# A change to a kernel

A Trainium2 kernel in raw Bass. Each change is traced through the code before it is run; then its result is given, and at the end why.

## The inputs

From the reference program:

~~~python
kernel_name = 'mk_dlrm_tower_d1_rec_r8_031a1e'
~~~

The reference program's inputs, by name, type and shape:

~~~text
dense_ctx: float32 [1024, 16]
ids: int32 [1024, 16]
tbl_0: float32 [1000, 256]
tbl_1: float32 [1250, 256]
tbl_2: float32 [1250, 256]
tbl_3: float32 [1000, 256]
tbl_4: float32 [1000, 256]
tbl_5: float32 [1000, 256]
tbl_6: float32 [1250, 256]
tbl_7: float32 [12500, 256]
tbl_8: float32 [1000, 256]
tbl_9: float32 [1250, 256]
tbl_10: float32 [12500, 256]
tbl_11: float32 [1250, 256]
tbl_12: float32 [12500, 256]
tbl_13: float32 [12500, 256]
tbl_14: float32 [12500, 256]
tbl_15: float32 [12500, 256]
W_top1: float32 [64, 512]
b_top1: float32 [512]
W_top2: float32 [512, 256]
b_top2: float32 [256]
W_top3: float32 [256, 1]
L0_rec_Ws: float32 [3, 16, 256]
L0_rec_bs: float32 [3, 16]
~~~

## The kernel

This version passes the check below. Lines that stand in the diff are not repeated here, as marked.

~~~python
from contextlib import ExitStack
import concourse.bass as bass
from concourse import mybir
# ... lines 4 to 10 stand in the diff
B = 1024
F = 16
E = 256
HALVES = E // P
FE = HALVES * P
TILES = B // P
STEPS = F // 2
LAYERS = 3
CTX = 16
H_IN = LAYERS * F + CTX
# ... lines 21 to 44 stand in the diff
            return ctx.enter_context(nc.sbuf_tensor(name, shape, dt))
        def ps(name, shape, dt=F32):
            return ctx.enter_context(nc.psum_tensor(name, shape, dt))
        def sem(name):
            return ctx.enter_context(nc.semaphore(name))
        idx = sb("idx", [P, 2, F], I32)
        rows = sb("rows", [P, F, E])
        xt = sb("xt", [P, 2, F, FE])
# ... lines 53 to 72 stand in the diff
        w2 = sb("w2", [P, H1 // P, H2])
        h_t = sb("h_t", [H_IN, P])
        hid1 = sb("hid1", [P, H1 // P, P])
# ... lines 76 to 83 stand in the diff
        weights_loaded = sem("weights_loaded")
# ... lines 85 to 102 stand in the diff
        y_summed = sem("y_summed")
        h_turned = sem("h_turned")
        h_copied = sem("h_copied")
        hid1_ready = sem("hid1_ready")
        hid1_relued = sem("hid1_relued")
        hid2_ready = sem("hid2_ready")
        hid2_relued = sem("hid2_relued")
        score_ready = sem("score_ready")
        score_copied = sem("score_copied")
        out_written = sem("out_written")
        ids_t = ids.rearrange("(t p) f -> t p f", p=P)
        ctx_t = dense_ctx.rearrange("(t p) c -> t p c", p=P)
        def need(eng, semaphore, value):
            if not isinstance(value, int) or value > 0:
# ... lines 117 to 135 stand in the diff
        @block.sync
        def _(sp):
            sp.dma_start(idx[:, 0, :], ids_t[0]).then_inc(idx_loaded[0], 16)
            sp.dma_start(idx[:, 1, :], ids_t[1]).then_inc(idx_loaded[1], 16)
            sp.dma_start(w_rows[:, :], Ws.rearrange("l o e -> (l o) e")).then_inc(weights_loaded, 16)
            sp.dma_start(vec_rows[0:4, :], b_top1.rearrange("(c p) -> c p", p=P)).then_inc(weights_loaded, 16)
            sp.dma_start(vec_rows[4:6, :], b_top2.rearrange("(c p) -> c p", p=P)).then_inc(weights_loaded, 16)
            sp.dma_start(vec_rows[6:8, :], W_top3.rearrange("(c p) o -> c (p o)", p=P)).then_inc(weights_loaded, 16)
            sp.dma_start(bias_all[:, :], bs.rearrange("l o -> (l o)").partition_broadcast(P)).then_inc(weights_loaded, 16)
            sp.dma_start(w1[:, :], W_top1).then_inc(weights_loaded, 16)
            sp.dma_start(w2[:, :, :], W_top2.rearrange("(c p) n -> p c n", p=P)).then_inc(weights_loaded, 16)
            sp.dma_start(h[:, 0, LAYERS * F:H_IN], ctx_t[0]).then_inc(ctx_loaded[0], 16)
            sp.dma_start(h[:, 1, LAYERS * F:H_IN], ctx_t[1]).then_inc(ctx_loaded[1], 16)
            def tile(t, parity):
                sp.wait_ge(turned, STEPS * t + STEPS)
                sp.dma_start(idx[:, parity, :], ids_t[t + 2]).then_inc(idx_loaded[parity], 16)
                sp.wait_ge(h_turned, t + 1)
                sp.dma_start(h[:, parity, LAYERS * F:H_IN], ctx_t[t + 2]).then_inc(ctx_loaded[parity], 16)
            with sp.Fori(0, TILES // 2 - 1) as pair:
                tile(2 * pair, 0)
                tile(2 * pair + 1, 1)
            sp.wait_ge(score_copied, TILES)
            sp.dma_start(out.rearrange("b o -> o b"), score[:, :]).then_inc(out_written, 16)
            sp.wait_ge(out_written, 16)
        @block.gpsimd
        def _(pool):
            pool.memset(ident[:, :], 0.0).then_inc(zeroed, 1)
            pool.wait_ge(zeroed, 1)
            pool.affine_select(out=ident[:, :], in_=ident[:, :], compare_op=ALU.not_equal, fill=1.0,
                               base=0, pattern=[[-1, P]], channel_multiplier=1).then_inc(ident_ready, 1)
            def gather(parity, j):
                for f in (2 * j, 2 * j + 1):
                    pool.indirect_dma_start(
                        out=rows[:, f, :], out_offset=None, in_=tables[f],
                        in_offset=bass.IndirectOffsetOnAxis(ap=idx[:, parity, f:f + 1], axis=0),
                    ).then_inc(rows_landed[j], 16)
            def multiply(t, parity, j):
                n = POOL_G[j]
                new_x = xt[:, parity, 2 * j:2 * j + 2, :]
                old_x = xt[:, parity, 0:n, :]
                out_ = prod[:, SLOT[j]:SLOT[j] + MAIN[j], :].rearrange("p (f g) e -> p f g e", f=2)[:, :, 0:n, :]
                if n == 1:
                    pool.tensor_tensor(out_[:, :, 0, :], old_x.to_broadcast([P, 2, FE]), new_x,
                                       ALU.mult).then_inc(pool_mult, 1)
                else:
                    pool.tensor_tensor(out_, old_x.unsqueeze(1).to_broadcast([P, 2, n, FE]),
                                       new_x.unsqueeze(2).to_broadcast([P, 2, n, FE]),
                                       ALU.mult).then_inc(pool_mult, 1)
            def tile(t, parity):
                gathered = 0
                for j in range(STEPS):
                    if POOL_G[j]:
                        if gathered == 0 and not is_last(t):
                            pool.wait_ge(idx_loaded[1 - parity], loads(t + 1, 1 - parity))
                        pool.wait_ge(copied, STEPS * t + j + 1)
                        free_slots(pool, t, j)
                        multiply(t, parity, j)
                        if not is_last(t):
                            for g in range(gathered, j + 1):
# ... lines 195 to 201 stand in the diff
            pool.wait_ge(idx_loaded[0], 16)
            for j in range(STEPS):
                gather(0, j)
# ... lines 205 to 250 stand in the diff
            def copy_score(t):
# ... lines 252 to 326 stand in the diff
                out_ = prod[:, SLOT[j]:SLOT[j] + MAIN[j], :].rearrange("p (f g) e -> p f g e", f=2)[:, :, g0:g1, :]
# ... lines 328 to 386 stand in the diff
        @block.tensor
        def _(pe):
            pe.wait_ge(weights_loaded, 16 * 7)
            pe.wait_ge(ident_ready, 1)
            for half in range(HALVES):
                pe.transpose(mlp[:, half * 64:half * 64 + LAYERS * F], w_rows[:, half * P:(half + 1) * P],
                             ident[0:LAYERS * F, 0:LAYERS * F])
# ... lines 394 to 453 stand in the diff
                for c in range(H1 // P):
                    last = pe.matmul(mlp[:, c * P:(c + 1) * P], w1[:, c * P:(c + 1) * P], h_t[:, :],
                                     start=True, stop=True)
                last.then_inc(hid1_ready, 1)
            def top2(t):
                pe.wait_ge(hid1_relued, t + 1)
                for m in range(H2 // P):
                    for c in range(H1 // P):
                        last = pe.matmul(mlp[:, m * P:(m + 1) * P], w2[:, c, m * P:(m + 1) * P], hid1[:, c, :],
                                         start=(c == 0), stop=(c == H1 // P - 1))
                last.then_inc(hid2_ready, 1)
            def top3(t):
                pe.wait_ge(hid2_relued, t + 1)
                for c in range(H2 // P):
                    last = pe.matmul(mlp[0:1, 0:P], vec[:, 6 + c:7 + c], hid2[:, c, :],
# ... lines 469 to 497 stand in the diff
_TABLES = [f"tbl_{f}" for f in range(F)]
_INS = ["dense_ctx", "ids", *_TABLES, "W_top1", "b_top1", "W_top2", "b_top2", "W_top3", "L0_rec_Ws", "L0_rec_bs"]
def kernel(**inputs):
    import numpy as np
    import concourse.bacc as bacc
    from concourse.bass_utils import run_bass_kernel_spmd
    nc = bacc.Bacc("TRN2", target_bir_lowering=False, num_devices=1)
    arrays, args = {}, {}
    for name in _INS:
        a = np.ascontiguousarray(inputs[name])
        arrays[f"in_{name}"] = a
        args[name] = nc.dram_tensor(f"in_{name}", a.shape, mybir.dt.from_np(a.dtype), kind="ExternalInput").ap()
    out = nc.dram_tensor("out", (B, 1), F32, kind="ExternalOutput").ap()
    build(nc, args["dense_ctx"], args["ids"], [args[n] for n in _TABLES], args["W_top1"], args["b_top1"],
          args["W_top2"], args["b_top2"], args["W_top3"], args["L0_rec_Ws"], args["L0_rec_bs"], out)
    r = run_bass_kernel_spmd(nc, [arrays], core_ids=[0])
    return r.results[0]["out"]
~~~

## The check

Each version is built for the chip and then run in the instruction-level simulator with its race detector on. The run must end, and the outputs must be finite and agree with the reference within bounds. A version can fail by a data race, a semaphore race, a deadlock, NaN or inf, wrong values, a read of memory that it has not written, or a refusal by the build. The simulator fills memory that was never written with NaN and refuses most reads of bytes that still belong to an earlier tile.

## Change 1, to the kernel above

~~~diff
--- before.py
+++ after.py
@@ -4,7 +4,6 @@
 ALU = mybir.AluOpType
 ACT = mybir.ActivationFunctionType
 F32 = mybir.dt.float32
-BF16 = mybir.dt.bfloat16
 I32 = mybir.dt.int32
 AX_X = mybir.AxisListType.X
 P = 128
@@ -21,24 +20,33 @@
 H1 = 512
 H2 = 256
 MAIN = [4 * j for j in range(STEPS)]
-FIRST_PAIR = [2 * j + sum(MAIN[:j]) for j in range(STEPS)]
-ODD_PAIR = 2 * STEPS + sum(MAIN)
-PAIRS = ODD_PAIR + STEPS
-BANK = 32
-BANKS = -(-PAIRS // BANK)
-BANK_PAIRS = [min(BANK, PAIRS - BANK * k) for k in range(BANKS)]
-RING = sum(MAIN[:6])
-SLOT = [sum(MAIN[:j]) if j < 6 else sum(MAIN[6:j]) for j in range(STEPS)]
+RING = sum(MAIN[:STEPS - 1])
+SLOT = [sum(MAIN[:j]) if j < STEPS - 1 else 0 for j in range(STEPS)]
+GROUP = 4
+GROUP_SLOT = [SLOT[j] + GROUP * i for j in range(STEPS) for i in range(MAIN[j] // GROUP)]
+ROUNDS = len(GROUP_SLOT) // 4
+ROUND_STEP = [min(j for j in range(STEPS) if sum(MAIN[:j + 1]) >= 4 * GROUP * (r + 1)) for r in range(ROUNDS)]
+DIAG_ROUND = ROUNDS
+ODD_ROUND = ROUNDS + 1
+N_ROUND = ROUNDS + 2
+BANKS = 5
+BANK_ROUND = [1, 3, 5, DIAG_ROUND, ODD_ROUND]
+BANK_COLS = [GROUP * P] * 4 + [2 * P]
+SUM_SLOTS = sum(BANK_COLS) // P
 POOL_G = [0, 0, 1, 1, 2, 2, 3, 3]
 N_DVE = STEPS - 1
 N_POOL = sum(g > 0 for g in POOL_G) + 1
 XBANKS = 4
-SIGNAL_PAIRS = sorted({n - 1 for n in FIRST_PAIR[1:] + [ODD_PAIR, PAIRS] + [BANK * (k + 1) for k in range(BANKS - 1)]})
-USED = [SIGNAL_PAIRS.index(n - 1) + 1 for n in FIRST_PAIR[1:] + [ODD_PAIR, PAIRS]]
-FULL = [SIGNAL_PAIRS.index(min(BANK * (k + 1), PAIRS) - 1) + 1 for k in range(BANKS)]
-N_USED = len(SIGNAL_PAIRS)
+ACC_OF_BANK = [0, 1, 1, 0, 1]
+ACC_OF_PT = 0
+SETUP_STEPS = 10
 def pool_done(j):
     return sum(g > 0 for g in POOL_G[:j + 1])
+def last_round(slots):
+    groups = [i for i, s in enumerate(GROUP_SLOT) if s in slots]
+    return max(i for i in groups if i < (sum(MAIN[:STEPS - 1]) // GROUP)) // 4
+def last_round_any(slots):
+    return max(i for i, s in enumerate(GROUP_SLOT) if s in slots) // 4
 def build(nc, dense_ctx, ids, tables, W_top1, b_top1, W_top2, b_top2, W_top3, Ws, bs, out):
     with ExitStack() as ctx:
         def sb(name, shape, dt=F32):
@@ -53,20 +61,22 @@
         prod = sb("prod", [P, RING, FE])
         diag = sb("diag", [P, F, FE])
         odd = sb("odd", [P, STEPS, FE])
-        relu0 = sb("relu0", [P, 2, BANK * F])
-        part0 = sb("part0", [P, BANKS, F])
-        y = sb("y", [P, 2, F // 2, F * F])
+        relu0 = sb("relu0", [P, SUM_SLOTS, P])
+        pt = sb("pt", [P, GROUP * P])
+        y = sb("y", [P, 2, F // 4, F // 2, 4 * F])
         h = sb("h", [P, 2, P])
         ident = sb("ident", [P, P])
-        ones_bf = sb("ones_bf", [P, P], BF16)
+        fold = sb("fold", [P, F])
+        second = sb("second", [P, 1])
         w_rows = sb("w_rows", [LAYERS * F, E])
-        w0 = sb("w0", [P, HALVES, F])
-        w0_half = sb("w0_half", [P, HALVES, F])
+        w0 = sb("w0", [P, HALVES, 2, 2 * F])
+        w0_half = sb("w0_half", [P, HALVES, 2 * F])
         w12 = sb("w12", [P, HALVES, 2 * F])
         bias_all = sb("bias_all", [P, LAYERS * F])
-        bias_rest = sb("bias_rest", [P, 2, F])
-        bias_part = sb("bias_part", [P, 3, F], BF16)
-        bias_mat = sb("bias_mat", [P, PAIRS, F], BF16)
+        bias_masked = sb("bias_masked", [P, F])
+        bias0 = sb("bias0", [P, 1])
+        bias0_2nd = sb("bias0_2nd", [P, 1])
+        bias_bank = sb("bias_bank", [P, 3])
         vec_rows = sb("vec_rows", [8, P])
         vec = sb("vec", [P, 8])
         w1 = sb("w1", [H_IN, H1])
@@ -76,8 +86,8 @@
         hid2 = sb("hid2", [P, H2 // P, P])
         score = sb("score", [1, B])
         x_ps = [ps(f"x_ps{i}", [P, 2, FE]) for i in range(XBANKS)]
-        acc = [ps(f"acc{i}", [P, BANK * F]) for i in range(2)]
-        p_ps = ps("p_ps", [P, 2, F, F])
+        acc = [ps(f"acc{i}", [P, GROUP * P]) for i in range(2)]
+        p_ps = ps("p_ps", [P, F // 4, 2, F, 4])
         mlp = ps("mlp", [P, H1])
         idx_loaded = [sem(f"idx_loaded{i}") for i in range(2)]
         ctx_loaded = [sem(f"ctx_loaded{i}") for i in range(2)]
@@ -85,18 +95,19 @@
         rows_landed = [sem(f"rows_landed{j}") for j in range(STEPS)]
         zeroed = sem("zeroed")
         ident_ready = sem("ident_ready")
-        ones_ready = sem("ones_ready")
         setup_turned = sem("setup_turned")
         setup_copied = sem("setup_copied")
-        bias_step = sem("bias_step")
+        setup_step = sem("setup_step")
         turned = sem("turned")
         copied = sem("copied")
         squared = sem("squared")
         dve_mult = sem("dve_mult")
         pool_mult = sem("pool_mult")
-        pairs_done = sem("pairs_done")
-        acc_relued = sem("acc_relued")
-        bank_summed = sem("bank_summed")
+        rounds_done = sem("rounds_done")
+        projected = sem("projected")
+        relued = sem("relued")
+        pt_copied = sem("pt_copied")
+        z0_summed = sem("z0_summed")
         z0_ready = sem("z0_ready")
         p_ready = sem("p_ready")
         y_ready = sem("y_ready")
@@ -117,19 +128,24 @@
                 eng.wait_ge(semaphore, value)
         def over_tiles(eng, tile):
             tile(0, 0)
-            with eng.Fori(0, TILES // 2 - 1) as pair:
-                tile(2 * pair + 1, 1)
+            tile(1, 1)
+            with eng.Fori(0, TILES // 2 - 2) as pair:
                 tile(2 * pair + 2, 0)
+                tile(2 * pair + 3, 1)
+            tile(TILES - 2, 0)
             tile(TILES - 1, 1)
         def loads(t, parity):
             return 8 * (t - parity) + 16
         def free_slots(eng, t, j):
-            if j >= 6:
-                eng.wait_ge(pairs_done, N_USED * t + (USED[3] if j == 6 else USED[5]))
-            else:
-                need(eng, pairs_done, N_USED * (t - 1) + (USED[6] if j < 4 else USED[7]))
+            slots = range(SLOT[j], SLOT[j] + MAIN[j])
+            if j == STEPS - 1:
+                eng.wait_ge(rounds_done, N_ROUND * t + last_round(slots) + 1)
+            elif not is_first(t):
+                eng.wait_ge(rounds_done, N_ROUND * (t - 1) + last_round_any(slots) + 1)
         def is_first(t):
             return isinstance(t, int) and t == 0
+        def has_before(t, n):
+            return not isinstance(t, int) or t >= n
         def is_last(t):
             return isinstance(t, int) and t == TILES - 1
         block = ctx.enter_context(nc.Block())
@@ -195,7 +211,7 @@
                                 gather(1 - parity, g)
                             gathered = j + 1
                 pool.wait_ge(copied, STEPS * t + STEPS)
-                need(pool, pairs_done, N_USED * t)
+                need(pool, rounds_done, N_ROUND * t)
                 by_pair = xt[:, parity, :, :].rearrange("p (j two) e -> p j two e", two=2)
                 pool.tensor_tensor(odd[:, :, :], by_pair[:, :, 0, :], by_pair[:, :, 1, :],
                                    ALU.mult).then_inc(pool_mult, 1)
@@ -205,46 +221,56 @@
             over_tiles(pool, tile)
         @block.scalar
         def _(act):
+            act.wait_ge(setup_step, 2)
             act.wait_ge(setup_turned, 1)
             for half in range(HALVES):
-                act.copy(w0[:, half, :], mlp[:, half * 64:half * 64 + F])
-                act.mul(w0_half[:, half, :], mlp[:, half * 64:half * 64 + F], 0.5)
-                act.copy(w12[:, half, :], mlp[:, half * 64 + F:half * 64 + 3 * F])
+                turned_w = mlp[:, half * 64:half * 64 + LAYERS * F]
+                act.copy(w0[:, half, 0, 0:F], turned_w[:, 0:F])
+                act.copy(w0[:, half, 1, F:2 * F], turned_w[:, 0:F])
+                act.mul(w0_half[:, half, F:2 * F], turned_w[:, 0:F], 0.5)
+                act.copy(w12[:, half, :], turned_w[:, F:3 * F])
             act.copy(vec[:, :], mlp[:, P:P + 8]).then_inc(setup_copied, 1)
             def features(t, parity, j):
                 act.wait_ge(turned, STEPS * t + j + 1)
-                if j == 0 and not is_first(t) and not (isinstance(t, int) and t == 1):
-                    act.wait_ge(p_ready, t - 1)
+                if j == 0 and has_before(t, 2):
+                    act.wait_ge(projected, t - 1)
+                    act.wait_ge(pool_mult, N_POOL * (t - 1))
                 act.copy(xt[:, parity, 2 * j:2 * j + 2, :], x_ps[j % XBANKS][:, :, :]).then_inc(copied, 1)
-                if not is_first(t):
-                    act.wait_ge(pairs_done, N_USED * (t - 1) + USED[j])
-                act.activation(diag[:, 2 * j:2 * j + 2, :], x_ps[j % XBANKS][:, :, :], ACT.Square).then_inc(squared, 1)
-            def relu_bank(t, parity, k):
-                act.wait_ge(pairs_done, N_USED * t + FULL[k])
-                need(act, bank_summed, BANKS * t + k - 1)
-                n = BANK_PAIRS[k] * F
-                act.activation(relu0[:, (BANKS * parity + k) % 2, 0:n], acc[(BANKS * parity + k) % 2][:, 0:n],
-                               ACT.Relu, scale=2.0).then_inc(acc_relued, 1)
+            def squares(t, parity, q):
+                if q == 0:
+                    need(act, rounds_done, N_ROUND * (t - 1) + DIAG_ROUND + 1 if has_before(t, 1) else 0)
+                act.wait_ge(copied, STEPS * t + 2 * q + 2)
+                act.activation(diag[:, 4 * q:4 * q + 4, :], xt[:, parity, 4 * q:4 * q + 4, :],
+                               ACT.Square).then_inc(squared, 1)
+            def relu_bank(t, k):
+                act.wait_ge(rounds_done, N_ROUND * t + BANK_ROUND[k] + 1)
+                if k == 0 and has_before(t, 1):
+                    act.wait_ge(z0_summed, t)
+                n = BANK_COLS[k] // P
+                act.activation(relu0[:, GROUP * k:GROUP * k + n, :].rearrange("p n b -> p (n b)"),
+                               acc[ACC_OF_BANK[k]][:, 0:BANK_COLS[k]], ACT.Relu,
+                               bias=bias_bank[:, max(k - 2, 0):max(k - 2, 0) + 1], scale=2.0).then_inc(relued, 1)
+            def copy_pt(t):
+                act.wait_ge(projected, t + 1)
+                need(act, p_ready, t)
+                act.copy(pt[:, :], acc[ACC_OF_PT][:, :]).then_inc(pt_copied, 1)
             def sum_layer(t, parity, layer, half):
                 act.wait_ge(y_ready, 4 * t + 2 * (layer - 1) + half + 1)
                 for i in range(F // 2):
                     o = layer * F + half * (F // 2) + i
-                    last = act.activation(y[:, half, i, :], y[:, half, i, :], ACT.Relu,
+                    last = act.activation(y[:, half, :, i, :], y[:, half, :, i, :], ACT.Relu,
                                           bias=bias_all[:, o:o + 1], accum_out=h[:, parity, o:o + 1])
                 last.then_inc(y_summed, 1)
             def copy_h(t):
                 act.wait_ge(h_turned, t + 1)
-                need(act, hid1_ready, t)
                 act.copy(h_t[:, :], mlp[0:H_IN, 0:P]).then_inc(h_copied, 1)
             def relu_hid1(t):
                 act.wait_ge(hid1_ready, t + 1)
-                need(act, hid2_ready, t)
                 for c in range(H1 // P):
                     last = act.activation(hid1[:, c, :], mlp[:, c * P:(c + 1) * P], ACT.Relu, bias=vec[:, c:c + 1])
                 last.then_inc(hid1_relued, 1)
             def relu_hid2(t):
                 act.wait_ge(hid2_ready, t + 1)
-                need(act, score_ready, t)
                 for c in range(H2 // P):
                     last = act.activation(hid2[:, c, :], mlp[:, c * P:(c + 1) * P], ACT.Relu, bias=vec[:, 4 + c:5 + c])
                 last.then_inc(hid2_relued, 1)
@@ -252,75 +278,78 @@
                 act.wait_ge(score_ready, t + 1)
                 act.copy(score[:, bass.ts(t, P)], mlp[0:1, 0:P]).then_inc(score_copied, 1)
             def tile(t, parity):
-                first = is_first(t)
-                second = isinstance(t, int) and t == 1
                 for j in range(STEPS):
                     if j + 3 < STEPS:
                         features(t, parity, j + 3)
                     elif not is_last(t):
                         features(t + 1, 1 - parity, j + 3 - STEPS)
-                    if not first:
+                    if has_before(t, 1):
                         if j == 0:
-                            relu_bank(t - 1, 1 - parity, 3)
-                            relu_bank(t - 1, 1 - parity, 4)
+                            relu_bank(t - 1, 3)
+                            relu_bank(t - 1, 4)
                         if j == 3:
                             sum_layer(t - 1, 1 - parity, 1, 0)
                         if j == 4:
                             sum_layer(t - 1, 1 - parity, 1, 1)
+                        if j == 7:
+                            sum_layer(t - 1, 1 - parity, 2, 0)
+                    if has_before(t, 2):
+                        if j == 2:
+                            copy_h(t - 2)
+                        if j == 3:
+                            relu_hid1(t - 2)
+                        if j == 4:
+                            relu_hid2(t - 2)
+                        if j == 5:
+                            copy_score(t - 2)
+                    if 3 <= j <= 6:
+                        squares(t, parity, j - 3)
                     if j == 5:
-                        relu_bank(t, parity, 0)
-                    if j == 6:
-                        relu_bank(t, parity, 1)
+                        relu_bank(t, 0)
                     if j == 7:
-                        relu_bank(t, parity, 2)
-                        if not first:
-                            sum_layer(t - 1, 1 - parity, 2, 0)
+                        relu_bank(t, 1)
+                        copy_pt(t)
+                        relu_bank(t, 2)
+                        if has_before(t, 1):
                             sum_layer(t - 1, 1 - parity, 2, 1)
-                if not first:
-                    copy_h(t - 1)
-                    relu_hid1(t - 1)
-                    relu_hid2(t - 1)
-                    copy_score(t - 1)
             for j in range(3):
                 features(0, 0, j)
+            act.wait_ge(setup_step, SETUP_STEPS)
             over_tiles(act, tile)
             t = TILES - 1
-            relu_bank(t, 1, 3)
-            relu_bank(t, 1, 4)
+            relu_bank(t, 3)
+            relu_bank(t, 4)
+            for step in (copy_h, relu_hid1, relu_hid2, copy_score):
+                step(t - 1)
             for layer in (1, 2):
                 for half in range(2):
                     sum_layer(t, 1, layer, half)
-            copy_h(t)
-            relu_hid1(t)
-            relu_hid2(t)
-            copy_score(t)
+            for step in (copy_h, relu_hid1, relu_hid2, copy_score):
+                step(t)
         @block.vector
         def _(dve):
+            dve.memset(w0[:, :, :, :], 0.0).then_inc(setup_step, 1)
+            dve.memset(w0_half[:, :, :], 0.0).then_inc(setup_step, 1)
             dve.memset(h[:, :, H_IN:P], 0.0)
-            dve.memset(ones_bf[:, :], 1.0).then_inc(ones_ready, 1)
-            dve.memset(bias_mat[:, :, :], 0.0).then_inc(bias_step, 1)
+            steps = [2]
+            def link(instruction):
+                instruction.then_inc(setup_step, 1)
+                steps[0] += 1
+                dve.wait_ge(setup_step, steps[0])
+            dve.wait_ge(ident_ready, 1)
             dve.wait_ge(weights_loaded, 16 * 7)
-            steps = [1]
-            def link(instruction):
-                instruction.then_inc(bias_step, 1)
-                steps[0] += 1
-                dve.wait_ge(bias_step, steps[0])
-            link(dve.tensor_copy(bias_part[:, 0, :], bias_all[:, 0:F]))
-            link(dve.tensor_tensor(bias_rest[:, 0, :], bias_all[:, 0:F], bias_part[:, 0, :], ALU.subtract))
-            link(dve.tensor_copy(bias_part[:, 1, :], bias_rest[:, 0, :]))
-            link(dve.tensor_tensor(bias_rest[:, 1, :], bias_rest[:, 0, :], bias_part[:, 1, :], ALU.subtract))
-            link(dve.tensor_copy(bias_part[:, 2, :], bias_rest[:, 1, :]))
-            for i in range(3):
-                row = slice(32 * i, 32 * i + 1)
-                part = bias_part[row, i:i + 1, :]
-                link(dve.tensor_copy(bias_mat[row, :, :], part.to_broadcast([1, PAIRS, F])))
-                for j in range(STEPS):
-                    last = dve.tensor_scalar(bias_mat[row, FIRST_PAIR[j]:FIRST_PAIR[j] + 2, :],
-                                             part.to_broadcast([1, 2, F]), 0.5, None, ALU.mult)
-                link(last)
+            link(dve.tensor_reduce(fold[:, :], ident[:, :].rearrange("p (k o) -> p o k", o=F), AX_X, ALU.add))
+            link(dve.tensor_reduce(second[:, :], ident[:, :].rearrange("p (k o) -> p k o", o=2 * F)[:, :, F:2 * F],
+                                   mybir.AxisListType.XY, ALU.add))
+            link(dve.tensor_tensor(bias_masked[:, :], fold[:, :], bias_all[:, 0:F], ALU.mult))
+            link(dve.tensor_reduce(bias0[:, :], bias_masked[:, :], AX_X, ALU.add))
+            link(dve.tensor_tensor(bias0_2nd[:, :], bias0[:, :], second[:, :], ALU.mult))
+            link(dve.tensor_scalar(bias_bank[:, 0:1], bias0[:, :], 2.0, None, ALU.mult))
+            link(dve.tensor_tensor(bias_bank[:, 1:2], bias_bank[:, 0:1], bias0_2nd[:, :], ALU.subtract))
+            link(dve.tensor_tensor(bias_bank[:, 2:3], bias_bank[:, 1:2], bias0_2nd[:, :], ALU.subtract))
+            assert steps[0] == SETUP_STEPS
             def multiply(t, parity, j):
                 dve.wait_ge(copied, STEPS * t + j + 1)
-                dve.wait_ge(squared, STEPS * t + j + 1)
                 free_slots(dve, t, j)
                 g0, g1 = POOL_G[j], 2 * j
                 n = g1 - g0
@@ -328,59 +357,41 @@
                 a = xt[:, parity, g0:g1, :].unsqueeze(1).to_broadcast([P, 2, n, FE])
                 b = x_ps[j % XBANKS][:, :, :].unsqueeze(2).to_broadcast([P, 2, n, FE])
                 dve.tensor_tensor(out_, a, b, ALU.mult).then_inc(dve_mult, 1)
-            def sum_bank(t, parity, k):
-                dve.wait_ge(acc_relued, BANKS * t + k + 1)
-                n = BANK_PAIRS[k]
-                dve.tensor_reduce(part0[:, k, :],
-                                  relu0[:, (BANKS * parity + k) % 2, 0:n * F].rearrange("p (n o) -> p o n", o=F),
-                                  AX_X, ALU.add).then_inc(bank_summed, 1)
-            def sum_layer0(t, parity):
-                dve.wait_ge(bank_summed, BANKS * (t + 1))
+            def copy_z0(t, parity):
+                dve.wait_ge(z0_summed, t + 1)
                 dve.wait_ge(ctx_loaded[parity], loads(t, parity))
-                dve.tensor_reduce(h[:, parity, 0:F], part0[:, :, :].rearrange("p k o -> p o k"),
-                                  AX_X, ALU.add).then_inc(z0_ready, 1)
+                dve.tensor_copy(h[:, parity, 0:F], mlp[:, 0:F]).then_inc(z0_ready, 1)
             def scale_layer(t, parity, layer, half):
-                if half == 0:
-                    if layer == 1:
-                        dve.wait_ge(z0_ready, t + 1)
-                        dve.wait_ge(p_ready, t + 1)
-                    else:
-                        dve.wait_ge(y_summed, 4 * t + 2)
-                if layer == 1:
+                if layer == 1 and half == 0:
+                    dve.wait_ge(z0_ready, t + 1)
+                    dve.wait_ge(p_ready, t + 1)
                     need(dve, y_summed, 4 * t)
+                if layer == 2 and half == 0:
+                    dve.wait_ge(y_summed, 4 * t + 2)
                 ho = F // 2
-                a = p_ps[:, layer - 1, half * ho:(half + 1) * ho, :].rearrange("p o f -> p (o f)")
+                a = p_ps[:, :, layer - 1, half * ho:(half + 1) * ho, :].rearrange("p c o i -> p c (o i)")
                 b = h[:, parity, (layer - 1) * F:layer * F]
-                dve.tensor_tensor(y[:, half, :, :].rearrange("p o (f g) -> p (o f) g", g=F),
-                                  a.unsqueeze(2).to_broadcast([P, ho * F, F]),
-                                  b.unsqueeze(1).to_broadcast([P, ho * F, F]), ALU.mult).then_inc(y_ready, 1)
+                dve.tensor_tensor(y[:, half, :, :, :].rearrange("p c o (i g) -> p c (o i) g", g=F),
+                                  a.unsqueeze(3).to_broadcast([P, F // 4, ho * 4, F]),
+                                  b.unsqueeze(1).unsqueeze(1).to_broadcast([P, F // 4, ho * 4, F]),
+                                  ALU.mult).then_inc(y_ready, 1)
             def tile(t, parity):
-                first = is_first(t)
                 for j in range(STEPS):
+                    if has_before(t, 1) and j == 2:
+                        copy_z0(t - 1, 1 - parity)
                     if j > 0:
                         multiply(t, parity, j)
-                    if not first:
-                        if j == 1:
-                            sum_bank(t - 1, 1 - parity, 2)
+                    if has_before(t, 1):
                         if j == 2:
-                            sum_bank(t - 1, 1 - parity, 3)
-                            sum_bank(t - 1, 1 - parity, 4)
-                            sum_layer0(t - 1, 1 - parity)
                             scale_layer(t - 1, 1 - parity, 1, 0)
                         if j == 3:
                             scale_layer(t - 1, 1 - parity, 1, 1)
                         if j == 6:
                             scale_layer(t - 1, 1 - parity, 2, 0)
                             scale_layer(t - 1, 1 - parity, 2, 1)
-                    if j == 6:
-                        sum_bank(t, parity, 0)
-                    if j == 7:
-                        sum_bank(t, parity, 1)
             over_tiles(dve, tile)
             t = TILES - 1
-            for k in (2, 3, 4):
-                sum_bank(t, 1, k)
-            sum_layer0(t, 1)
+            copy_z0(t, 1)
             for layer in (1, 2):
                 for half in range(2):
                     scale_layer(t, 1, layer, half)
@@ -394,60 +405,77 @@
             pe.transpose(mlp[:, P:P + 8], vec_rows[:, :], ident[0:8, 0:8]).then_inc(setup_turned, 1)
             def turn(t, j):
                 pe.wait_ge(rows_landed[j], 32 * t + 32)
-                q = STEPS * t + j - XBANKS
-                if not (isinstance(t, int) and q < 0):
+                if j >= XBANKS or has_before(t, 1):
                     before = t if j >= XBANKS else t - 1
                     jb = (j - XBANKS) % STEPS
+                    pe.wait_ge(copied, STEPS * before + jb + 1)
                     if jb > 0:
                         pe.wait_ge(dve_mult, N_DVE * before + jb)
-                    pe.wait_ge(squared, STEPS * before + jb + 1)
                 for f in range(2):
                     for half in range(HALVES):
                         last = pe.transpose(x_ps[j % XBANKS][:, f, half * P:(half + 1) * P],
                                             rows[:, 2 * j + f, half * P:(half + 1) * P], ident[:, :])
                 last.then_inc(turned, 1)
-            def contract(t, parity, n, lhs, weights):
-                k, c = divmod(n, BANK)
-                bank = acc[(BANKS * parity + k) % 2]
-                if c == 0:
-                    need(pe, acc_relued, BANKS * t + k - 1)
-                    pe.matmul(bank[:, 0:BANK_PAIRS[k] * F], ones_bf[:, :],
-                              bias_mat[:, n:n + BANK_PAIRS[k], :].rearrange("p n o -> p (n o)"),
-                              start=True, stop=False)
+            def bank_free(t, k):
+                if k == 0:
+                    need(pe, relued, BANKS * (t - 1) + 4 if has_before(t, 1) else 0)
+                elif k == 1:
+                    need(pe, relued, BANKS * t)
+                elif k == 2:
+                    pe.wait_ge(relued, BANKS * t + 2)
+                elif k == 3:
+                    pe.wait_ge(pt_copied, t + 1)
+                elif k == 4:
+                    pe.wait_ge(relued, BANKS * t + 3)
+            def contract(t, k, place, groups, weights, cols):
                 for half in range(HALVES):
-                    last = pe.matmul(bank[:, c * F:(c + 1) * F], lhs[:, half * P:(half + 1) * P],
-                                     weights[:, half, :], start=False,
-                                     stop=(c == BANK_PAIRS[k] - 1 and half == HALVES - 1))
-                if n in SIGNAL_PAIRS:
-                    last.then_inc(pairs_done, 1)
-            def step_pairs(t, parity, j):
-                pe.wait_ge(squared, STEPS * t + j + 1)
-                for f in range(2):
-                    contract(t, parity, FIRST_PAIR[j] + f, diag[:, 2 * j + f, :], w0_half)
-                if j > 0:
-                    pe.wait_ge(dve_mult, N_DVE * t + j)
-                if POOL_G[j]:
-                    pe.wait_ge(pool_mult, N_POOL * t + pool_done(j))
-                for i in range(MAIN[j]):
-                    contract(t, parity, FIRST_PAIR[j] + 2 + i, prod[:, SLOT[j] + i, :], w0)
-            def odd_pairs(t, parity):
+                    for c in range(4):
+                        last = pe.matmul(acc[ACC_OF_BANK[k]][32 * c:32 * c + 32, 0:cols], weights[:, half, :],
+                                         groups[c][:, :, half * P:(half + 1) * P],
+                                         start=(place == 0 and half == 0),
+                                         stop=((place == 1 or k == BANKS - 1) and half == HALVES - 1),
+                                         tile_position=(0, 32 * c))
+                last.then_inc(rounds_done, 1)
+            def product_round(t, r):
+                j = ROUND_STEP[r]
+                pe.wait_ge(dve_mult, N_DVE * t + j)
+                pe.wait_ge(pool_mult, N_POOL * t + pool_done(j))
+                if r % 2 == 0:
+                    bank_free(t, r // 2)
+                groups = [prod[:, GROUP_SLOT[4 * r + c]:GROUP_SLOT[4 * r + c] + GROUP, :] for c in range(4)]
+                contract(t, r // 2, r % 2, groups, w0[:, :, r % 2, :], GROUP * P)
+            def diag_round(t):
+                pe.wait_ge(squared, 4 * t + 4)
+                contract(t, 3, 1, [diag[:, 4 * c:4 * c + 4, :] for c in range(4)], w0_half, GROUP * P)
+            def odd_round(t):
                 pe.wait_ge(pool_mult, N_POOL * t + N_POOL)
-                for i in range(STEPS):
-                    contract(t, parity, ODD_PAIR + i, odd[:, i, :], w0)
+                bank_free(t, 4)
+                contract(t, 4, 0, [odd[:, 2 * c:2 * c + 2, :] for c in range(4)], w0[:, :, 0, :], 2 * P)
             def project(t, parity):
                 pe.wait_ge(copied, STEPS * t + STEPS)
+                pe.wait_ge(relued, BANKS * t + 1)
+                for half in range(HALVES):
+                    for c in range(4):
+                        last = pe.matmul(acc[ACC_OF_PT][32 * c:32 * c + 32, :], w12[:, half, :],
+                                         xt[:, parity, 4 * c:4 * c + 4, half * P:(half + 1) * P],
+                                         start=(half == 0), stop=(half == HALVES - 1), tile_position=(0, 32 * c))
+                last.then_inc(projected, 1)
+            def turn_pt(t):
+                pe.wait_ge(pt_copied, t + 1)
                 need(pe, y_ready, 4 * t)
-                for f in range(F):
-                    for half in range(HALVES):
-                        last = pe.matmul(p_ps[:, :, :, f].rearrange("p l o -> p (l o)"),
-                                         xt[:, parity, f, half * P:(half + 1) * P], w12[:, half, :],
-                                         start=(f == 0 and half == 0), stop=(f == F - 1 and half == HALVES - 1))
+                for i in range(4):
+                    last = pe.transpose(p_ps[:, :, :, :, i].rearrange("p c l o -> p (c l o)"),
+                                        pt[:, i * P:(i + 1) * P], ident[:, :])
                 last.then_inc(p_ready, 1)
-            def turn_h(t, parity):
-                pe.wait_ge(z0_ready, t + 1)
+            def sum_z0(t):
+                pe.wait_ge(relued, BANKS * (t + 1))
+                for n in range(SUM_SLOTS):
+                    last = pe.matmul(mlp[:, 0:F], relu0[:, n, :], fold[:, :], start=(n == 0), stop=(n == SUM_SLOTS - 1))
+                last.then_inc(z0_summed, 1)
+            def turn_h(t, parity, newest):
                 pe.wait_ge(y_summed, 4 * t + 4)
                 pe.wait_ge(ctx_loaded[parity], loads(t, parity))
-                need(pe, score_copied, t)
+                pe.wait_ge(z0_ready, newest + 1)
                 pe.transpose(mlp[:, 0:P], h[:, parity, :], ident[:, :]).then_inc(h_turned, 1)
             def top1(t):
                 pe.wait_ge(h_copied, t + 1)
@@ -469,29 +497,42 @@
                                      start=(c == 0), stop=(c == H2 // P - 1))
                 last.then_inc(score_ready, 1)
             def tile(t, parity):
-                first = is_first(t)
-                second = isinstance(t, int) and t == 1
                 for j in range(STEPS):
                     if j + 3 < STEPS:
                         turn(t, j + 3)
                     elif not is_last(t):
                         turn(t + 1, j + 3 - STEPS)
-                    step_pairs(t, parity, j)
-                odd_pairs(t, parity)
-                project(t, parity)
-                if not first:
-                    turn_h(t - 1, 1 - parity)
-                    top1(t - 1)
-                    top2(t - 1)
-                    top3(t - 1)
+                    if has_before(t, 1) and j == 1:
+                        sum_z0(t - 1)
+                    if has_before(t, 2):
+                        if j == 2:
+                            turn_h(t - 2, parity, t - 1)
+                        if j == 3:
+                            top1(t - 2)
+                        if j == 4:
+                            top2(t - 2)
+                        if j == 5:
+                            top3(t - 2)
+                    for r in range(ROUNDS):
+                        if ROUND_STEP[r] == j:
+                            product_round(t, r)
+                            if r == 3:
+                                project(t, parity)
+                diag_round(t)
+                turn_pt(t)
+                odd_round(t)
             for j in range(3):
                 turn(0, j)
             pe.wait_ge(setup_copied, 1)
-            pe.wait_ge(ones_ready, 1)
-            pe.wait_ge(bias_step, 1 + 5 + 6)
+            pe.wait_ge(setup_step, SETUP_STEPS)
             over_tiles(pe, tile)
             t = TILES - 1
-            turn_h(t, 1)
+            sum_z0(t)
+            turn_h(t - 1, 0, t)
+            top1(t - 1)
+            top2(t - 1)
+            top3(t - 1)
+            turn_h(t, 1, t)
             top1(t)
             top2(t)
             top3(t)
~~~

### Trace

**Step 1. The diff, hunk by hunk.**
- BF16 goes.
- Constants: the pair tables become rounds. RING, SLOT, GROUP_SLOT, ROUND_STEP, BANK_ROUND, BANK_COLS, ACC_OF_BANK and SETUP_STEPS are set.
- SBUF: `relu0`, `y`, `w0` and `w0_half` are reshaped. `pt`, `fold`, `second` and small bias tiles are new. `bias_mat` and `ones_bf` go.
- PSUM: `acc` is [P, 512] twice, and `p_ps` is reordered.
- Semaphores: `setup_step`, `rounds_done`, `projected`, `relued`, `pt_copied` and `z0_summed` are new.
- `over_tiles` and `free_slots` change. Pool waits on `rounds_done` before `odd`.
- ACT: padded weights, `squares` read from `xt`, new `relu_bank`, `copy_pt`, and the MLP chain delayed by two tiles with its `need` lines removed.
- DVE: bias setup, `copy_z0`, `scale_layer` on the new layout.
- PE: column-tiled `contract`, `bank_free`, `project`, `turn_pt`, `sum_z0`, and a new order in `tile`.

**Step 2. Constants by hand.** MAIN = 0, 4, 8, 12, 16, 20, 24, 28, with running sums 0, 4, 12, 24, 40, 60, 84, 112. RING = 84. SLOT = 0, 0, 4, 12, 24, 40, 60, 0. There are 28 groups, so ROUNDS = 7. ROUND_STEP takes the first j whose sum reaches 16, 32, 48, 64, 80, 96, 112, which gives 3, 4, 5, 6, 6, 7, 7. DIAG_ROUND = 7, ODD_ROUND = 8, N_ROUND = 9. SUM_SLOTS = 2304 / 128 = 18.

**Step 3. Space.** `prod` is 86016 bytes, `xt` 32768, `rows`, `diag` and `y` 16384 each, `relu0` 9216, `odd` 8192, `w2` and `score` 4096 each, `pt`, `w1` and `hid1` 2048 each. With the small tiles the sum is about 205.8 thousand bytes. The Trainium skill's SBUF page gives about 208 KiB usable, or 212992 bytes, so roughly 7 KB remain. PSUM holds four `x_ps`, two `acc`, `p_ps` and `mlp`, each 2 KiB: exactly eight banks.

**Step 4. Is the bias and weight algebra right?** `w0[:, half, 0, 0:F]` and `w0[:, half, 1, F:2*F]` carry W and the memset supplies zeros elsewhere, so place 0 fills rows 0-15 of a quadrant and place 1 adds rows 16-31. `second` is 1 where p mod 32 is at least 16. `bias_bank` is therefore 2b; 2b then b for the diagonal rows; 2b then 0 for the odd bank. The index `max(k - 2, 0)` picks 0, 0, 0, 1, 2. The products number 112 + 16 + 8 = 136, all pairs. The values agree.

**Step 5. Do four column tiles clear each other's sums?** Each writes `acc[...][32 * c:32 * c + 32, ...]`. The Trainium skill's PSUM page states that the clear covers the bank times the written quadrants, so each `start` touches only its own quadrant. `tile_position=(0, 32 * c)` matches the output's start partition.

**Step 6. Setup counts.** Two memsets give 2, and eight `link` calls bring `setup_step` to 10, equal to SETUP_STEPS. ACT waits for 2 before it writes into `w0`. ACT's wait for 10 protects `bias_bank`, and PE's wait for 10 protects `fold`. Every dependent DVE operation waits through `link`.

**Step 7. Do the removed MLP waits leave a race?** `copy_h` overwrites `h_t`, which top1 of the tile before reads. It waits `h_turned`, raised by a PE transpose issued after that top1, and the Trainium skill says PE matmuls complete in program order. `sum_z0(t - 1)` overwrites `mlp` after `relued` reaches 5t, which ACT raises after the earlier `copy_score`. `turn_h` then waits `z0_ready` at `newest + 1`, so the DVE copy has finished. These close on queue order and semaphores together.

**Step 8. Are the two accumulators freed before reuse?** `acc[0]` goes bank 0, projection, bank 3; `acc[1]` goes banks 1, 2, 4. Project waits `relued` 5t + 1, bank 2 waits 5t + 2, bank 3 waits `pt_copied`, bank 4 waits 5t + 3. Memory is protected. Whether every such wait can be met depends on ACT's issue order.

**Step 9. PE in tile 0, by hand.** The prologue turns steps 0, 1, 2, so `turned` reaches 3. j = 0 to 4 turn steps 3 to 7, giving 8. Round 0 runs at j = 3, round 1 at j = 4. At j = 5 `turn(1, 0)` gives 9 and round 2 runs, since `bank_free(0, 1)` needs 0. At j = 6 `turn(1, 1)` gives 10. Round 3 runs, then `project(0, 0)` waits `relued >= 1`, and then round 4, also at step 6, calls `bank_free(0, 2)`: `pe.wait_ge(relued, BANKS * t + 2)`, which is 2.

**Step 10. ACT in tile 0.** At j = 5 it does `features(1, 1, 0)`, needing `turned` 9, then squares, then `relu_bank(0, 0)`, needing `rounds_done` 2, and `relued` becomes 1. PE's project passes. At j = 6 it does `features(1, 1, 1)`, needing 10, and squares. At j = 7 the first call is `features(t + 1, 1 - parity, j + 3 - STEPS)`, that is `features(1, 1, 2)`. Its first line is `act.wait_ge(turned, STEPS * t + j + 1)` = 8 + 2 + 1 = 11. Only after it comes `if j == 7: relu_bank(t, 1)`, the increment that makes `relued` 2.

**Step 11. Can `turned` reach 11?** The eleventh increment is `turn(1, 2)`, issued by PE at j = 7, after the round loop of j = 6. PE is held in that loop by round 4, waiting for `relued >= 2`. ACT is held before `relu_bank(0, 1)`, waiting for `turned >= 11`. No other engine increments either semaphore. Reading ROUND_STEP again: for r = 4 the target is 80, step 5 reaches 60 and step 6 reaches 84, so round 4 does belong to step 6. The cycle is closed and independent of timing.

**Step 12. Remaining places.** SP withholds idx for tile 3 until `h_turned` 1, which PE's tile 2 produces at j = 2 without needing Pool's tile 2 product at j = 2; that adds no cycle. `turn_pt` writes `p_ps` with a uniform stride of 4 over 128 columns, and `scale_layer` reads the same c, l, o, i order.

**Step 13. Weighing.** Setup, bank clears and buffer reuse hold up, and no operand looks illegal. The fault met first, on every schedule, is in tile 0: PE in round 4 waits for ACT's second bank relu, while ACT waits for a transpose that PE issues later. The forecast is a hang before any output is written.

Verdict before the run: it deadlocks (chance of passing: 3 in 100).

### Result

The version deadlocked.

~~~text
DeadlockException: Deadlock detected!
simulate(): machine quiescent with 51 timeline(s) still parked — deadlock:
  core 0 I-1299: parked on SemWait { wait: SyncWait { sync_type: semaphore, id: 123, ant_name: Some("rounds_done"), wait_mode: sem_ge_imm, wait_value: Some(6), wait_reg: None }, receive_overhead_ns: 7 }
  core 0 I-1673: parked on SemWait { wait: SyncWait { sync_type: semaphore, id: 125, ant_name: Some("relued"), wait_mode: sem_ge_imm, wait_value: Some(2), wait_reg: None }, receive_overhead_ns: 29 }
  core 0 I-227: parked on SemWait { wait: SyncWait { sync_type: semaphore, id: 119, ant_name: Some("copied"), wait_mode: sem_ge_imm, wait_value: Some(11), wait_reg: None }, receive_overhead_ns: 8 }
[cut]
~~~

## Trying a fix

Steps 9 to 11 found it. The message's `relued` 2 is PE's round 4; `copied` 11 is Pool's step 2 of tile 1, and `rounds_done` 6 likely DVE's step 1 there. ACT's `turned` 11 is in the cut part. `relu_bank(t, 1)` must precede ACT's step-7 `features`.

~~~diff
--- before.py
+++ after.py
@@ -307,6 +307,7 @@
                     if j == 5:
                         relu_bank(t, 0)
+                    if j == 6:
+                        relu_bank(t, 1)
                     if j == 7:
-                        relu_bank(t, 1)
                         copy_pt(t)
                         relu_bank(t, 2)
~~~

At step 6 ACT needs `rounds_done` 9t + 4, which PE's round 3 supplies before round 4 asks for `relued` 5t + 2. The order of the bank relus, and so every count, stays. `copy_pt` still precedes `relu_bank(t, 2)`, as rounds 5 and 6 require. Later waits, recounted into the last tile, close. The risk left is a race or wrong value in the new column tiling or layouts, hidden so far by the hang. Chance of passing: 86 in 100.

The patched version passed the check.

The pass confirms that the cycle is gone and shows no second fault; the patched version was not run on a chip. The patch cures the hang. It gives up only the issue of `features(t + 1, 1 - parity, 2)` and, from tile 1 on, of `sum_layer(t - 1, 1 - parity, 2, 0)` ahead of `relu_bank(t, 1)`. One phrase is false, "as rounds 5 and 6 require": `relu_bank(t, 2)` needs round 5, which waits for no `pt_copied`, so `copy_pt` could also follow it.

## Why change 1 failed

The rule comes from the code: each engine issues in order, so an increment must not stand behind a wait that only work after its consumer can meet. Before the change, `relu_bank(t, parity, 1)` stood at ACT's step 6, and the bank that needed it, bank 3, began at pair 96, in PE's step 6. A chip would hang as well: no semaphore increment can arrive (not run).

The trace in hindsight. Steps 9 to 11 decided it, and they hold.

The recount gives the same values: `ROUND_STEP` 3, 4, 5, 6, 6, 7, 7; `turned` 10 after PE's step 6; `relued` 1; about 205.8 thousand bytes of SBUF.

The patched version settles that the setup algebra, the column-tiled clears, the removed MLP waits and the reuse of the accumulators hold in the simulator. It does not settle them for the chip. The trace did not follow the stall on to DVE and Pool, whose waits make up two of the three printed lines. It named no second fault, and nothing in its finding rested on left-out lines.

To carry over. When a change spreads accumulation rounds over software-pipelined steps and reuses two accumulators, write out both engines' issue order for the first tile. Check that each release of a bank is issued before any wait on work that the other engine issues after the round needing that bank, especially where one step holds two rounds.
